# A change to a kernel

A Trainium2 kernel in raw Bass. Each change is traced through the code before it is run; then its result is given, and at the end why.

## The inputs

From the reference program:

~~~python
kernel_name = 'mk_seq_preln_d1_jaxref_r4_43890f'
_drawn_inputs = setup_inputs
def setup_inputs(seed: int=0):
    np.random.seed(seed)
    _w = jnp.asarray
    def _L0_attn_setup():
        import jax, jax.numpy as jnp
        import numpy as np
        HEADS = 32
        key = jax.random.key(seed)
        ks = jax.random.split(key, 5)
        H = 1024
        B, S = (2, 512)
        w_scale = 1.0 / np.sqrt(H)
        return {'x': jax.random.normal(ks[0], (B, S, H), dtype=jnp.float32), 'attn_qkvw': jax.random.normal(ks[1], (H, 3 * H), dtype=jnp.float32) * w_scale, 'attn_qkvb': jax.random.normal(ks[2], (3 * H,), dtype=jnp.float32) * 0.02, 'attn_ow': jax.random.normal(ks[3], (H, H), dtype=jnp.float32) * w_scale, 'attn_ob': jax.random.normal(ks[4], (H,), dtype=jnp.float32) * 0.02}
    _L0_attn_in = _L0_attn_setup()
    def _L0_ffn_setup():
        import jax, jax.numpy as jnp
        import numpy as np
        D = 1024
        F = 2752
        B, S = (4, 512)
        key = jax.random.key(seed)
        k_x, k_g, k_u, k_d = jax.random.split(key, 4)
        scale = 0.02
        return {'x': jax.random.normal(k_x, (B, S, D), dtype=jnp.float32), 'W_gate': jax.random.normal(k_g, (F, D), dtype=jnp.float32) * scale, 'W_up': jax.random.normal(k_u, (F, D), dtype=jnp.float32) * scale, 'W_down': jax.random.normal(k_d, (D, F), dtype=jnp.float32) * scale}
    _L0_ffn_in = _L0_ffn_setup()
    _d = {'L0_attn_x': _L0_attn_in['x'], 'L0_attn_attn_qkvw': _L0_attn_in['attn_qkvw'], 'L0_attn_attn_qkvb': _L0_attn_in['attn_qkvb'], 'L0_attn_attn_ow': _L0_attn_in['attn_ow'], 'L0_attn_attn_ob': _L0_attn_in['attn_ob'], 'L0_ffn_W_gate': _L0_ffn_in['W_gate'], 'L0_ffn_W_up': _L0_ffn_in['W_up'], 'L0_ffn_W_down': _L0_ffn_in['W_down']}
    _x0 = _d['L0_attn_x']
    _d['L0_attn_x'] = jax.random.normal(jax.random.fold_in(jax.random.key(seed), 1), (2, 1024, 1024), dtype=_x0.dtype)
    del _x0
    return _d
def setup_inputs(seed=0):
    import zlib
    import numpy as np
    out = dict(_drawn_inputs(seed))
    spreads = {}
    factors = {'L0_attn_attn_qkvb': 2.756, 'L0_attn_attn_ob': 2.815}
    for name, (base, spread) in spreads.items():
        noise = np.random.default_rng([zlib.crc32(name.encode()), seed]).standard_normal(out[name].shape)
        drawn = base * np.exp(spread * noise) if base else spread * noise
        out[name] = jnp.asarray(drawn.astype(out[name].dtype))
    for name, factor in factors.items():
        out[name] = (out[name] * factor).astype(out[name].dtype)
    return out
~~~

## The kernel

This version passes the check below. Parts that the changes do not touch are left out, as marked.

~~~python
import concourse.bass as bass
from concourse import mybir
from contextlib import ExitStack
B, S, H, HEADS, HD, F = 2, 1024, 1024, 32, 32, 2752
P = 128
KT = H // P
TT = S // P
NF = (F + P - 1) // P
FL = F - (NF - 1) * P
GH = 8
NG = HEADS // GH
ALL = B * HEADS
VW = 66
NPU = 5
LAG = 3
LEAD = 48
PACE = 3
AHEAD = 11
EPS = 1e-5
SCALE = HD ** -0.5
POOL_PL = (1, 4, 7, 10, 13)
NU = NF - 1
CH = NF // 2
DP = TT // 2 * B
AHEAD_G = 5
RING = 7
NW = 3 * NG
FIRST = [(0,), (1,), (2, 3), (4, 5), (6, 7)]
PARTS = [[(0, 0)], [(1, 1), (0, 1), (0, 0)], [(1, 1), (0, 1)], [(0, 1), (0, 0)], [(1, 1), (0, 1), (0, 0), (1, 0)], [(1, 0)], [(1, 1)]]
TAKEN = [0, 2, 4, 6, 8, 10, 11, 11, 11]
TAKEN_4 = [0, 2, 4, 6, 7, 9, 11, 11, 11]
PLACE = [(0, 1, 2, 3, 4, 5, 6), (1, 2, 4)]
WHOLE = (0, 3, 5, 6)
def schedule():
    steps, made, later, clock = [], {}, [], [0]
    def step(*s):
        steps.append(s)
        made[s] = clock[0]
    def defer(units, *s):
        later.append([units, s])
    follow = {}
    def due():
        clock[0] += 1
        for d in later:
            d[0] -= 1
        for d in [d for d in later if d[0] <= 0]:
            later.remove(d)
            step(*d[1])
            for units, s in follow.get(d[1][0], lambda *a: ())(*d[1][1:]):
                defer(units, *s)
    def until(*s):
        while s not in made:
            due()
# ... lines 54 to 71 left out
    def paired(n, i):
        for m in (2 * i, 2 * i + 1):
            for g in range(2):
                step("tr", n, m, g)
        step("e", n, i)
    def transposed(n, t):
        for g in range(2):
            step("tr", n, t, g)
            step("trh", n, t, g)
            step("trl", n, t, g)
    def norm(i):
        step("norm", i)
        for t in FIRST[i]:
            if t + 4 < TT:
                step("xload", t + 4)
# ... lines 87 to 100 left out
    def weighed(i):
        until(*(("wlo", i, 3) if i < NW else ("wpair", i, 3)))
    groups = []
    def bank(rest=1):
        while len(groups) >= 2 and clock[0] < made.get(groups[-2], clock[0]) + rest:
            yield None
    def past(g):
        while g >= 2 and ("ctx", GH * (g - 1) - 1, TT - 1, 1) not in made:
            yield None
    def v_group(g):
        loaded(3 * g + 1)
        weighed(3 * g)
        yield from past(g)
        for t in range(TT):
            yield from v_tile(g, t)
        loaded(3 * g + 2)
    def v_tile(g, t):
        yield from bank()
        for k in range(KT):
            step("v", g, t, k)
            if k == KT - 1:
                groups.append(("vl", g, t))
                defer(2, "vh", g, t)
            yield 1.5
# ... lines 125 to 133 left out
        for half in range(2):
# ... lines 135 to 151 left out
    def turned(t):
        while ("nready", 1, t) not in made:
            yield None
        for g in range(2):
            yield from bank(2)
            step("tr", 1, t, g)
            groups.append(("trl", 1, t, g))
            defer(1, "trh", 1, t, g)
            yield 2
        if t + 5 < TT:
            defer(2, "nload", 1, t + 5)
    def second_batch():
        defer(5, "nload", 1, 4)
        yield from turned(2)
        loaded(NW + 1)
        yield from past(NG)
        for t in range(TT):
            yield from v_tile(NG, t)
            if t + 3 < TT:
                yield from turned(t + 3)
        loaded(NW + 2)
        yield from qk_chunk(KT, 0)
        yield from qk_chunk(KT, 1)
# ... lines 175 to 232 left out
    def background():
        for b in range(B):
            if b:
                yield from second_batch()
            for c in range(1, KT):
                if c % 2 == 0:
                    yield from v_group(NG * b + c // 2)
                yield from qk_chunk(KT * b + c, 0)
                yield from qk_chunk(KT * b + c, 1)
        yield from project(0)
    def run(steps_of):
        for _ in steps_of:
            due()
    def load_stack(j):
        if j < ALL:
            while ("qk", j // 4, 1, 1, KT - 1) not in made:
                more()
            for what in range(2):
                for half in range(2):
                    until("qkst", j // 4, what, half)
            step("stack", j)
    def scores(j, t, half):
        step("a", j, t, half)
        if t == TT - 1 and half == 1:
            step("mm", j)
            defer(2, "mrow", j)
# ... lines 259 to 286 left out
    for what in range(2):
        for half in range(2):
# ... lines 289 to 291 left out
    def target(s):
        for (s0, w0), (s1, w1) in zip(marks, marks[1:]):
            if s <= s1:
                return w0 + (w1 - w0) * (s - s0) / (s1 - s0)
        return 1e9
    bg, spent = background(), 0
    def more():
        nonlocal spent
        w = next(bg)
        if w is None:
            due()
        else:
            spent += w
        return w
    def fill(s):
        nonlocal spent
        most = spent + 6
        while spent < min(target(s) + 4, most):
            w = next(bg, None)
            if w is None:
                break
            spent += w
# ... lines 314 to 324 left out
    def context(j, t, half):
        if t == 0 and half == 0:
            while ("v", j // GH, TT - 1, KT - 1) not in made:
                more()
            until("vl", j // GH, TT - 1)
        step("ctx", j, t, half)
        if t == TT - 1:
            step("u", j, half)
            if half == 1:
                defer(2, "ust", j)
                if j % 4 == 3:
                    sums.append(j // 4)
    def inverse(c):
        until("ust", 4 * c + 3)
        step("zin", c)
        defer(6 if c < B * KT - 1 else 4, "zinv", c)
    last = 2 * ALL * TT
    for u in range(last):
        j, t, half = u // 16, u // 2 % TT, u % 2
# ... lines 344 to 396 left out
def products(u):
    return 3 if u % NF == NU else 7
def operands(u):
    return 2 if u % NF == NU else 7
# ... lines 401 to 405 left out
    def then(u, q, *steps):
        follow.setdefault((u, q), []).extend(steps)
# ... lines 408 to 416 left out
    for m, at_, hi, lo in ((0, (NU - 1, 1), (NU - 1, 3), (NU - 1, 4)), (1, (NU - 1, 2), (NU - 1, 4), (NU - 1, 5)),
                           (2, (NU - 1, 4), (NU, 0), (NU, 1))):
# ... lines 419 to 421 left out
    for q, at_ in ((0, (NU, 0)), (3, (NU, 1)), (5, (NU, 2)), (6, (NU, 2))):
# ... lines 423 to 429 left out
    for f, at_ in enumerate([(late - 2, 1)] * 4 + [(late - 2, 2)] * 4 + [(late - 2, 4)] * 3):
        then(*at_, ("tload", f))
    for f, at_ in enumerate([(late - 2, q) for q in (3, 3, 4, 4, 5, 5, 6, 6)] + [(late - 1, 0), (late - 1, 0), (late - 1, 1)]):
# ... lines 433 to 456 left out
        for half, r in ((0, last - 1), (1, last)) if u % NF < NU else ((1, 1), (0, 2)):
# ... lines 458 to 512 left out
def of_v(g, t):
    return g * TT + t + 1
def of_qk(c, what, half):
    return (c * 2 + what) * 2 + half + 1
def of_tile(j, t, half):
    return (j * TT + t) * 2 + half + 1
def of_split(i):
    return 4 * (i + 1)
def of_weights_of(i):
    return ("v_wl", of_split(i)) if i < NW else (f"d_ws{i % 2}", 128 * ((i - NW) // 2 + 1))
def of_kept(i):
    return f"d_wk{i % 2}", 128 * (i // 2 + 1)
def of_wh(i, n):
    return ("a_wh", i * 4 + n + 1) if i < 2 else ("g_wh", (i - 2) * 4 + n + 1)
def of_part(c, half):
    return 2 * c + half + 1
def of_tr(n, t, g):
    return (n * TT + t) * 2 + g + 1
def of_norm(n, t):
    return n * TT + t + 1
def of_rstd(n, i=0):
    return i + 1 if n == 0 else len(FIRST) + n
def of_o(n, half):
    return 2 * n + half + 1
def of_product(u, q):
    return u // NF * (7 * NU + 3) + u % NF * 7 + q + 1
def of_operand(u, q):
    return u // NF * (7 * NU + 2) + u % NF * 7 + q + 1
def of_sum(u, n):
    return u // NF * (7 * NU + 2) + u % NF * 7 + n + 1
def of_weights(u, n):
    return u // NF * 4 * NU + u % NF * 4 + n + 1
def of_hidden(u, half):
    return 2 * u + (half if u % NF < NU else 1 - half) + 1
def of_block(b, m):
    return 2 * (7 * b + m + 1)
def of_block_of(b, q):
    return of_block(b, PLACE[b].index(q))
def block_parts(q):
    if q not in WHOLE:
        return []
    return [slice(0, 2), slice(2, 4)] if q == 0 else [slice(0, 4)]
def of_down(q, j, n=0):
    return (0, 0, DP, 2 * DP, 4 * DP, 5 * DP, 6 * DP)[q] + (2 * j + n if q == 3 else j) + 1
def of_combined(m):
    q, f = divmod(m, CH)
    return sum(CH * (len(p) - 1) for p in PARTS[:q]) + (f + 1) * (len(PARTS[q]) - 1)
def of_y_part(block, j):
    return {"x": j, "z": DP + 2 * j, "u": DP + 2 * j + 1, "y": 3 * DP + j}[block] + 1
def of_pair_hi(n, i):
    return 4 * (i + 1) if n == 2 else 16 + 6 * (i + 1)
def of_pair(n, i):
    return 4 * (i + 1) if n == 2 else 16 + 8 * (i + 1)
def on_pool(n):
    return n % 16 in POOL_PL and n // 16 < ALL - 1
def pool_lows(n):
    heads = min(n // 16, ALL - 1)
    return heads * len(POOL_PL) + (sum(m < n % 16 for m in POOL_PL) if heads < ALL - 1 else 0)
class Line:
    def __init__(self, engine, sems):
        self.engine, self.sems, self.passed = engine, sems, {}
    def wait_ge(self, name, n):
        if n > self.passed.get(name, 0):
            self.passed[name] = n
            self.engine.wait_ge(self.sems[name], n)
SEMS = ["d_const", "d_idt", "d_w", "g_wh", "a_wh", "v_wl", "p_tr", "a_xh", "v_xl", "v_st", "v_var", "a_sd", "v_rq", "v_n", "d_s", "v_ss",
        "p_v", "a_vh", "v_vl", "p_qk", "a_qh", "v_ql", "d_stg0", "d_stg1", "d_st0", "d_st1", "d_st2",
        "p_a", "v_mx", "v_mm", "p_m", "v_mh", "v_ml", "d_m0", "d_m1", "p_st", "a_p", "a_ph", "g_pl", "v_pl", "p_pv",
        "a_u", "d_u0", "d_u1", "d_z0", "d_z1", "v_r", "d_r0", "d_r1", "d_c0", "d_c1", "g_cs", "v_cs", "a_ch", "v_cl", "d_cs",
        "d_o", "d_os", "a_oh", "v_ol", "d_bo", "d_ct0", "d_ct1", "d_ct2", "d_xr0", "d_xr1", "d_xr2", "g_xr", "p_o", "v_o", "v_os",
        "d_ys0", "d_ys1", "d_ys2", "a_e", "v_e", "d_bs", "a_bh", "v_bl", "d_g0", "d_g1", "g_s", "a_gh", "v_gl",
        "p_g", "a_x", "v_po", "a_sl", "v_h", "g_hs", "v_ms", "g_t", "a_th", "v_tl", "a_sh", "v_sl", "a_dx", "v_dp", "g_y", "d_out", "p_y", "v_one"] + [f"d_x{t}" for t in range(4)] + [f"d_t{i}" for i in range(CH)] + [f"d_a{q}" for q in range(7)]
SEMS += [f"d_wo{half}{n}" for half in range(2) for n in range(2)]
SEMS += ["d_wk0", "d_wk1", "d_ws0", "d_ws1", "d_bk"] + [f"d_b{q}" for q in range(7)] + [f"d_h{i}" for i in range(3)] + [f"d_yi{i}" for i in range(4)] + [f"d_n{t}" for t in range(TT)]
def program(nc, x, wqkv, bqkv, wo, bo, wgu, wt, wd, ident, out):
    f32, f32r = mybir.dt.float32, mybir.dt.float32r
    ALU, ACT, AX = mybir.AluOpType, mybir.ActivationFunctionType, mybir.AxisListType
    ctx = ExitStack()
    with ctx:
        s = {name: ctx.enter_context(nc.semaphore(name)) for name in SEMS}
        ps = [ctx.enter_context(nc.psum_tensor(f"ps{i}", [P, 512], f32)) for i in range(8)]
        def sb(name, shape, dt=f32):
            return ctx.enter_context(nc.sbuf_tensor(name, shape, dt))
        base = -(-nc.sbuf_base // 32) * 32
        xh = sb("xh", [P, KT, S], f32r)
        xl = sb("xl", [P, KT, S], f32r)
        idt = sb("idt", [P, P])
        bqkv_c = sb("bqkv_c", [P, 3 * KT])
        mv = sb("mv", [P, 4, TT, 2])
        st6 = sb("st6", [P, TT, 12])
        rs = sb("rs", [P, 4, TT])
        rq = sb("rq", [P, 4, TT])
        mx = sb("mx", [P, 2, TT, 2])
        mm = sb("mm", [P, 2, TT])
        zt = [sb(f"zt{i}", [P, HD]) for i in range(2)]
        zone = nc.sbuf_base + (base - nc.sbuf_base) % 1024
        def at(name, kb, shape, dt=f32, start=None):
            return nc.alloc_sbuf_tensor_at(name, shape, dt, offset=(zone if start is None else start) + int(1024 * kb))
        wh = at("wh", 0, [P, 2, KT, 256], f32r)
        wl = at("wl", 16, [P, 2, KT, 256], f32r)
        wraw = at("wraw", 32, [P, KT, 256])
        stg = [at(f"stg{i}", 40 + 4 * i, [P, 2, 512], f32r) for i in range(2)]
        qst = [at(f"qst{i}", 48 + 8 * i, [98, S], f32r) for i in range(3)]
        kst = [at(f"kst{i}", 52 + 8 * i, [98, S], f32r) for i in range(3)]
        pu = [at(f"pu{i}", 72 + 4 * i, [P, 512]) for i in range(NPU)]
        pl = [at(f"pl{i}", 72 + 4 * i, [P, 512], f32r) for i in range(NPU)]
        ph = [at(f"ph{i}", 74 + 4 * i, [P, 512], f32r) for i in range(NPU)]
        uu = [at(f"uu{i}", 92 + 4 * i, [65, S]) for i in range(2)]
        mh = at("mh", 100, [TT, 2, P], f32r)
        ml = at("ml", 101, [TT, 2, P], f32r)
        vt = [at(f"vt{i}", (102, 118.5)[i], [P, TT, GH, VW], f32r) for i in range(2)]
        ca, cb, cr = ([at(f"{n}{i}", (135, 72)[i] + k, [P, 512]) for i in range(2)] for n, k in (("ca", 0), ("cb", 2), ("cr", 4)))
        ch, cl = ([at(f"{n}{i}", (135, 72)[i] + k, [P, 512], f32r) for i in range(2)] for n, k in (("ch", 2), ("cl", 4)))
        ln_x = [at(f"ln_x{i}", 80 + 4 * i, [P, H]) for i in range(4)]
        ln_n = [at(f"ln_n{i}", (40, 44, 120, 124)[i], [P, H]) for i in range(4)]
        ln_s = at("ln_s", 141, [P, H])
        turn = {1: [at(f"turn1_{t}", (145, 149, 141, 40, 44)[t % 5], [P, H]) for t in range(TT)],
                2: [at(f"turn2_{t}", 64 + 4 * (t % 2), [P, H]) for t in range(TT)],
                3: [at(f"turn3_{t}", 64 + 4 * (t % 2), [P, H]) for t in range(TT)]}
        ct = [at(f"ct{i}", (0, 8, 24)[i], [P, 2, KT, P], f32r) for i in range(3)]
        xr = [at(f"xr{i}", (145, 149, 44)[i], [P, H]) for i in range(3)]
        oraw, olo = (at(n, 141, [P, 2, 256], dt) for n, dt in (("oraw", f32), ("olo", f32r)))
        ohi = at("ohi", 143, [P, 2, 256], f32r)
        bo_b = at("bo_b", 141, [P, H])
        eb = [at(f"eb{q}", 48 + 2 * q, [P, 4, P]) for q in range(7)]
# ... lines 638 to 663 left out
        def internal(name, shape):
            return nc.dram_tensor(name, shape, f32, kind="Internal").ap()
# ... lines 666 to 676 left out
        plan = schedule()
        def halves(half):
            return slice(512 * half, 512 * half + 512)
        def tile_of(t):
            return slice(P * t, P * t + P)
        def tile_at(m):
            return 4 * (m % 2) + m // 2
        def tr_bank(n, t, g):
            return ps[4 * (n - 2) + 2 * (t % 2) + g]
        def last_use(u, q):
            return of_product(u, q if u % NF < NU else q + 1)
        split_order = [(u, q) for u in range(B * NF) for q in range(operands(u))]
        def ring_free(n):
            return last_use(*split_order[n - RING]) if n >= RING else 0
        def bank_read(n):
            b, r = divmod(n, 7 * NU + 3)
            u, q = b * NF + min(r // 7, NU), r - 7 * min(r // 7, NU)
            if q == 0:
                return "a_x", u + 1
            return "v_po", of_sum(u, q - 1 if q < 3 or u % NF == NU else q)
        def gu_operand(u, q):
            raw, (s0, s1) = graw[u % 2], gs[u % 2]
            if u % NF == NU:
                return raw[:, 0, 4 * q:4 * q + 4, :]
            return (raw[:, 0, 0:4, :], s1[:, :, :], raw[:, 1, 0:4, :], s0[:, :, :], raw[:, 1, 4:8, :], raw[:, 0, 4:8, :], s1[:, :, :])[q]
        def block_raw(b, m):
            return (braw if b else whole)[PLACE[b][m]]
        def parts_of(n, i):
            return [eb[q][:, :, :] if n == 3 else whole[q][:, :, tile_of(i)] for q in range(7)]
        def block_free(b, q):
            return of_product(NF * b - 2, q) if q in (1, 2, 4) else of_product(NF * b - 1, {0: 0, 3: 1, 6: 1, 5: 2}[q])
        def slice_free(m):
            u = B * NF - 1
            return of_product(u - 1, (1, 1, 1, 1, 2, 2, 2, 2, 4, 4, 4)[m]) if m < CH else of_product(u, 2)
        def slice_loads(m):
            return sum(len(PARTS[q]) for q in range(m // CH + 1))
        def slice_temps(m):
            return tt[(m - CH) % 3]
        def down_read(v):
            q, j = divmod(v, DP)
            return ("v_dp", of_down(q, j, 1)) if q else ("a_dx", j + 1)
        def pe_program(e):
# ... lines 719 to 721 left out
            def product3(dst, ah, al, bh, bl, k, last):
                e.matmul(dst, ah, bh, start=(k == 0), stop=False)
                e.matmul(dst, al, bh, start=False, stop=False)
                return e.matmul(dst, ah, bl, start=False, stop=last)
            for what, *at_ in plan:
                if what == "tr":
# ... lines 728 to 739 left out
                    else:
# ... lines 741 to 744 left out
                        elif n == 2:
                            pe.wait_ge("a_ph", of_tile(ALL - 1, TT - 1, 1))
                            pe.wait_ge("v_mx", of_tile(ALL - 1, TT - 1, 1))
                            pe.wait_ge("v_ml", ALL)
                        else:
# ... lines 750 to 769 left out
                    i = product3(ps[6 + nb][:, 0:256], xh[:, k, z], xl[:, k, z], wh[:, w, k, :], wl[:, w, k, :], k, k == KT - 1)
                    if k == KT - 1:
                        i.then_inc(s["p_v"], 1)
                elif what == "qk":
                    c, kind, half, k = at_
                    u = 3 * (c // 2) + 1 + kind
                    if k == 0:
                        nb = groups % 2
                        groups += 1
                        pe.wait_ge(*of_weights_of(u))
                        pe.wait_ge("v_xl", of_tr(c // KT, TT - 1, 1))
                        pe.wait_ge(*freed[nb])
                        freed[nb] = ("v_ql", of_qk(c, kind, half))
                    cols, z = tile_of(c % 2), halves(half)
                    i = product3(ps[6 + nb][:, :], wh[:, u % 2, k, cols], wl[:, u % 2, k, cols], xh[:, k, z], xl[:, k, z], k, k == KT - 1)
                    if k == KT - 1:
                        i.then_inc(s["p_qk"], 1)
                elif what == "a":
                    j, t, half = at_
                    n = scored % 2
                    scored += 1
                    pe.wait_ge(f"d_st{j % 3}", 96 * (j // 3 + 1))
                    pe.wait_ge(*a_free[n])
                    a_free[n] = ("v_mx", of_tile(j, t, half))
                    e.matmul(ps[2 + n][:, :], qst[j % 3][0:96, tile_of(t)], kst[j % 3][0:96, halves(half)],
                             start=True, stop=True).then_inc(s["p_a"], 1)
                elif what == "mrow":
                    j, = at_
                    n = scored % 2
                    scored += 1
                    pe.wait_ge("v_mm", j + 1)
                    pe.wait_ge(*a_free[n])
                    a_free[n] = ("v_ml", j + 1)
                    e.transpose(ps[2 + n][0:TT, 0:P], mm[:, j % 2, :], idt[:, :]).then_inc(s["p_m"], 1)
                elif what == "p":
                    j, t, half = at_
                    n = of_tile(j, t, half)
                    if t == 0:
                        pe.wait_ge(f"d_m{j % 2}", 32 * (j // 2 + 1))
                        pe.wait_ge("v_one", 5)
                    pe.wait_ge("a_ph", n - 2)
                    e.matmul(ps[(n - 1) % 2][:, :], kst[j % 3][:, tile_of(t)], qst[j % 3][:, halves(half)],
                             start=True, stop=True).then_inc(s["p_st"], 1)
                elif what == "ctx":
                    j, t, half = at_
                    n = of_tile(j, t, half)
                    bk, sl = ps[4 + half], (n - 1) % NPU
                    vv = vt[j // GH % 2][:, t, j % GH, 0:65]
                    if t == 0:
                        pe.wait_ge("a_u", 2 * (j - 1) + half + 1)
                        pe.wait_ge("v_vl", of_v(j // GH, TT - 1))
                    pe.wait_ge("a_ph", n)
                    e.matmul(bk[0:65, :], vv, ph[sl][:, :], start=(t == 0), stop=False)
                    if on_pool(n - 1):
                        pe.wait_ge("g_pl", pool_lows(n))
                    else:
                        pe.wait_ge("v_pl", n - pool_lows(n))
                    e.matmul(bk[0:65, :], vv, pl[sl][:, :], start=False, stop=(t == TT - 1)).then_inc(s["p_pv"], 1)
                elif what == "o":
                    n, half, k = at_
                    sl, z = n % 3, halves(half)
                    if k == 0:
                        nb = groups % 2
                        groups += 1
                        pe.wait_ge(f"d_ct{sl}", 32 * (n // 3 + 1))
                        pe.wait_ge(*freed[nb])
                        freed[nb] = ("v_o", of_o(n, half))
                    pe.wait_ge(f"d_wo{half}{k // 4}", 64)
                    i = product3(ps[6 + nb][:, :], ct[sl][:, 0, k, :], ct[sl][:, 1, k, :], xh[:, k, z], xl[:, k, z], k, k == KT - 1)
                    if k == KT - 1:
                        i.then_inc(s["p_o"], 1)
                elif what == "g":
                    u, q = at_
                    n, b = of_product(u, q) - 1, u // NF
                    bk = ps[n % 4]
                    if n >= 4:
                        pe.wait_ge(*bank_read(n - 4))
                    else:
                        pe.wait_ge("a_e", of_pair_hi(2, 3))
# ... lines 849 to 853 left out
                    for i, (w, x_) in enumerate(terms):
# ... lines 855 to 859 left out
                        for k in range(4):
# ... lines 861 to 864 left out
                            m = product3(bk[:, :], gh[sl][:, k, :], gl[sl][:, k, :], bh[x_][:, k, :], bl[x_][:, k, :], 4 * i + k,
                                         4 * i + k == 4 * len(terms) - 1)
                    m.then_inc(s["p_g"], 1)
                elif what == "y":
                    v, = at_
# ... lines 870 to 876 left out
                    else:
                        pe.wait_ge("a_e", of_pair_hi(3, 3))
                        pe.wait_ge("v_e", of_pair(3, 3))
                    pe.wait_ge("v_sl", v + 1)
                    for f in range(CH):
                        m = CH * q + f
                        pe.wait_ge("v_tl", m + 1)
                        a, z = m % (2 * CH), v % 3
                        i = product3(bk[:, :], sh[z][:, f, :], sl_[z][:, f, :], th[a][:, :], tl[a][:, :], f, f == CH - 1)
                    i.then_inc(s["p_y"], 1)
        def act_program(e):
            act = Line(e, s)
            for what, *at_ in plan:
# ... lines 890 to 902 left out
                elif what == "trh":
# ... lines 904 to 910 left out
                    act.wait_ge("p_tr", of_tr(n, t, g))
                    e.activation(xh[:, 4 * g:4 * g + 4, tile_of(t)], bk[:, :].rearrange("p (k c) -> p k c", k=4), ACT.Copy).then_inc(s["a_xh"], 1)
                elif what == "vh":
                    g, t = at_
                    act.wait_ge("p_v", of_v(g, t))
                    if g >= 2:
                        act.wait_ge("p_pv", of_tile(GH * (g - 1) - 1, TT - 1, 1))
                    else:
                        act.wait_ge("p_tr", of_tr(0, TT - 1, 1) if g else 0)
                    src = ps[6 + bank_of["v", g, t]][:, 0:256].rearrange("p (h d) -> p h d", d=HD)
                    e.activation(vt[g % 2][:, t, :, 0:HD], src, ACT.Copy).then_inc(s["a_vh"], 1)
                elif what == "qh":
                    c, kind, half = at_
# ... lines 924 to 927 left out
                    act.wait_ge("p_tr", of_tr(c // KT, TT - 1, 1))
                    act.wait_ge(f"d_stg{sl}", 32 * ((n - 1) // 2))
                    bias = bqkv_c[:, KT * kind + c % KT:KT * kind + c % KT + 1]
                    e.activation(stg[sl][:, 0, :], ps[6 + bank_of["qk", c, kind, half]][:, :], ACT.Identity, bias=bias).then_inc(s["a_qh"], 1)
                elif what == "ones":
                    act.wait_ge("v_n", of_norm(0, TT - 1))
# ... lines 934 to 943 left out
                    act.wait_ge("p_pv", of_tile(j, TT - 1, half))
# ... lines 945 to 1022 left out
                elif what == "tsp":
                    m, = at_
                    a = m % (2 * CH)
                    act.wait_ge(f"d_t{m % CH}", 16 * slice_loads(m))
                    if len(PARTS[m // CH]) > 1:
                        act.wait_ge("g_t", of_combined(m))
                    e.activation(th[a][:, :], traw[a][:, :], ACT.Copy).then_inc(s["a_th"], 1)
                elif what == "y":
                    v, = at_
                    if v < DP:
                        act.wait_ge("p_y", v + 1)
                        act.wait_ge("v_bl", of_block(1, 2))
                        e.activation(blocks["x"][v][:, :], ps[(v + 4) % 8][:, :], ACT.Copy).then_inc(s["a_dx"], 1)
        def dve_program(e):
            dve = Line(e, s)
# ... lines 1038 to 1053 left out
            for what, *at_ in plan:
                if what == "norm":
                    i, = at_
                    tiles = FIRST[i]
                    for t in tiles:
                        dve.wait_ge(f"d_x{t % 4}", 16 * (t // 4 + 1))
                        for h in range(2):
                            e.bn_stats(st6[:, t, 6 * h:6 * h + 6], ln_x[t % 4][:, halves(h)]).then_inc(s["v_st"], 1)
                            stat += 1
                    dve.wait_ge("v_st", stat)
# ... lines 1064 to 1073 left out
                elif what in ("sstat", "ostat"):
# ... lines 1075 to 1082 left out
                    for h in at_[1:] or range(2):
                        e.bn_stats(st6[:, t, 6 * h:6 * h + 6], src[:, halves(h)]).then_inc(s["v_st"], 1)
                        stat += 1
                    if at_[1:] != (0,):
# ... lines 1087 to 1108 left out
                elif what == "wlo":
                    i, n = at_
                    sl, z = i % 2, slice(2 * n, 2 * n + 2)
                    dve.wait_ge(*of_wh(i, n))
                    e.tensor_tensor(wl[:, sl, z], wraw[:, z, :], wh[:, sl, z], ALU.subtract).then_inc(s["v_wl"], 1)
                elif what == "vl":
                    g, t = at_
                    dve.wait_ge("a_vh", of_v(g, t))
                    src = ps[6 + bank_of["v", g, t]][:, 0:256].rearrange("p (h d) -> p h d", d=HD)
                    hi, lo = vt[g % 2][:, t, :, 0:HD], vt[g % 2][:, t, :, HD:2 * HD]
                    e.tensor_tensor(lo, src, hi, ALU.subtract).then_inc(s["v_vl"], 1)
                elif what == "ql":
                    c, kind, half = at_
                    n = of_qk(c, kind, half)
                    sl = (n - 1) % 2
                    dve.wait_ge("a_qh", n)
                    bias = bqkv_c[:, KT * kind + c % KT:KT * kind + c % KT + 1]
                    e.scalar_tensor_tensor(stg[sl][:, 1, :], ps[6 + bank_of["qk", c, kind, half]][:, :], bias, stg[sl][:, 0, :],
                                           ALU.add, ALU.subtract).then_inc(s["v_ql"], 1)
                elif what == "ones":
                    dve.wait_ge("p_tr", of_tr(0, TT - 1, 1))
                    for i in range(3):
                        e.memset(kst[i][96:98, :].bitcast(f32), -1.0).then_inc(s["v_one"], 1)
                    for i in range(2):
                        e.memset(vt[i][:, :, :, 64:65].bitcast(f32), 1.0).then_inc(s["v_one"], 1)
                elif what == "a":
                    j, t, half = at_
                    dve.wait_ge("p_a", of_tile(j, t, half))
                    e.reduce_max(mx[:, j % 2, t, half:half + 1], ps[2 + bank_of["a", j, t, half]][:, :], AX.X).then_inc(s["v_mx"], 1)
                elif what == "mm":
                    j, = at_
                    dve.wait_ge("v_mx", of_tile(j, TT - 1, 1))
                    e.reduce_max(mm[:, j % 2, :], mx[:, j % 2, :, :], AX.X).then_inc(s["v_mm"], 1)
                elif what == "mrow":
                    j, = at_
                    bk = ps[2 + bank_of["mrow", j]]
                    dve.wait_ge("p_m", j + 1)
                    dve.wait_ge(f"d_m{j % 2}", 32 * (j // 2))
                    e.tensor_copy(mh[:, j % 2, :], bk[0:TT, 0:P]).then_inc(s["v_mh"], 1)
                    dve.wait_ge("v_mh", j + 1)
                    e.tensor_tensor(ml[:, j % 2, :], bk[0:TT, 0:P], mh[:, j % 2, :], ALU.subtract).then_inc(s["v_ml"], 1)
                elif what == "pl":
                    j, t, half = at_
                    n = of_tile(j, t, half)
                    sl = (n - 1) % NPU
                    if not on_pool(n - 1):
                        dve.wait_ge("a_ph", n)
                        e.tensor_tensor(pl[sl][:, :], pu[sl][:, :], ph[sl][:, :], ALU.subtract).then_inc(s["v_pl"], 1)
                elif what == "zinv":
                    c, = at_
# ... lines 1159 to 1178 left out
                elif what == "osum":
# ... lines 1180 to 1182 left out
                    dve.wait_ge("g_xr", n + 1)
                    e.tensor_tensor(xr[n % 3][:, z], ps[6 + bank_of["o", n, half]][:, :], xr[n % 3][:, z], ALU.add).then_inc(s["v_o"], 1)
                elif what == "e":
                    n, i = at_
# ... lines 1187 to 1217 left out
                elif what == "g":
# ... lines 1219 to 1222 left out
                    bk = ps[(n - 1) % 4]
                    dve.wait_ge("p_g", n)
                    if u % NF == NU:
                        dve.wait_ge("a_x", u + 1)
                        if q == 1:
                            dve.wait_ge("v_h", of_hidden(u - 1, 1))
                            dve.wait_ge("g_hs", 4 * (u // 2))
                            for i, (to, a) in enumerate(((gy[u % 2], 5), (gz[u % 2], 4))):
                                dve.wait_ge(f"d_a{a}", 16 * (u // 2))
                                e.memset(to[0:P - FL, :], 0.0).then_inc(s["v_ms"], 1)
                        to = (gu, gx)[q - 1]
                        e.tensor_tensor(to[:, :], bk[:, :], gx[:, :], ALU.add).then_inc(s["v_po"], 1)
                    elif q == 1:
                        dve.wait_ge("a_x", u + 1)
                        dve.wait_ge("v_h", of_hidden(u - 1, 1) if u else 0)
                        e.tensor_tensor(gu[:, :], bk[:, :], gx[:, :], ALU.add).then_inc(s["v_po"], 1)
                    elif q == 2:
                        dve.wait_ge("v_po", of_sum(u, 0))
                        if u >= 2:
                            dve.wait_ge("g_hs", 4 * (u // 2))
                            dve.wait_ge(f"d_a{5 * (u % 2)}", 16 * (u // 2))
                            dve.wait_ge("d_a4", 16 * (u // 2))
                        else:
                            dve.wait_ge(f"d_ys{1 - u}", 16 * (5 + u))
                        e.tensor_tensor(gy[u % 2][:, :], bk[:, :], gu[:, :], ALU.add).then_inc(s["v_po"], 1)
                    elif q == 3:
                        dve.wait_ge("v_po", of_sum(u, 1))
                        e.tensor_tensor(gz[u % 2][:, :], bk[:, :], gy[u % 2][:, :], ALU.add).then_inc(s["v_po"], 1)
                        e.tensor_tensor(gu[:, :], bk[:, :], gu[:, :], ALU.add).then_inc(s["v_po"], 1)
                    elif q == 4:
                        dve.wait_ge("v_po", of_sum(u, 2))
                        e.scalar_tensor_tensor(gy[u % 2][:, :], bk[:, :], -1.0, gy[u % 2][:, :], ALU.mult, ALU.add).then_inc(s["v_po"], 1)
                    elif q == 5:
                        e.tensor_tensor(gx[:, :], bk[:, :], gx[:, :], ALU.add).then_inc(s["v_po"], 1)
                    else:
                        dve.wait_ge("v_po", of_sum(u, 3))
                        e.tensor_tensor(gu[:, :], bk[:, :], gu[:, :], ALU.add).then_inc(s["v_po"], 1)
                elif what == "mul":
                    u, half = at_
                    w = slice(0 if u % NF < NU else P - FL, P)
                    gate, up = (gx, gu)[half], (gy, gz)[half][u % 2]
                    dve.wait_ge("a_sl", of_hidden(u, half))
                    if u % NF < NU:
                        dve.wait_ge("v_po", of_sum(u, 4 if half == 0 else 2))
                    e.tensor_tensor(up[w, :], up[w, :], gate[w, :], ALU.mult).then_inc(s["v_h"], 1)
                elif what == "hsp":
                    v, = at_
                    dve.wait_ge("a_sh", v + 1)
                    e.tensor_tensor(sl_[v % 3][:, :, :], sraw[v % 3][:, :, :], sh[v % 3][:, :, :], ALU.subtract).then_inc(s["v_sl"], 1)
                elif what == "tsp":
                    m, = at_
                    a = m % (2 * CH)
                    dve.wait_ge("a_th", m + 1)
                    e.tensor_tensor(tl[a][:, :], traw[a][:, :], th[a][:, :], ALU.subtract).then_inc(s["v_tl"], 1)
                elif what == "y":
                    v, = at_
# ... lines 1279 to 1282 left out
                    x_, u_, y_, z_ = (blocks[n][j] for n in "xuyz")
                    dve.wait_ge("p_y", v + 1)
                    if q == 1:
                        dve.wait_ge("a_dx", j + 1)
                        e.tensor_tensor(u_[:, :], bk[:, :], x_[:, :], ALU.add).then_inc(s["v_dp"], 1)
                    elif q == 2:
                        dve.wait_ge("v_dp", of_down(1, j))
                        e.tensor_tensor(y_[:, :], bk[:, :], u_[:, :], ALU.add).then_inc(s["v_dp"], 1)
                    elif q == 3:
                        dve.wait_ge("v_dp", of_down(2, j))
                        e.tensor_tensor(z_[:, :], bk[:, :], y_[:, :], ALU.add).then_inc(s["v_dp"], 1)
                        e.tensor_tensor(u_[:, :], bk[:, :], u_[:, :], ALU.add).then_inc(s["v_dp"], 1)
                    elif q == 4:
                        e.scalar_tensor_tensor(y_[:, :], bk[:, :], -1.0, y_[:, :], ALU.mult, ALU.add).then_inc(s["v_dp"], 1)
                    elif q == 5:
                        dve.wait_ge("g_y", of_y_part("x", j))
                        e.tensor_tensor(x_[:, :], bk[:, :], x_[:, :], ALU.add).then_inc(s["v_dp"], 1)
                    else:
                        dve.wait_ge("g_y", of_y_part("u", j))
                        e.tensor_tensor(u_[:, :], bk[:, :], u_[:, :], ALU.add).then_inc(s["v_dp"], 1)
        def pool_program(e):
            pool = Line(e, s)
            for what, *at_ in plan:
                if what == "whi" and at_[0] >= 2:
                    i, n = at_
                    sl, z = i % 2, slice(2 * n, 2 * n + 2)
                    pool.wait_ge("d_w", 16 * (i + 1))
                    pool.wait_ge(*of_kept(i - 2))
                    g, kind = divmod(i - 2, 3)
                    if kind == 0:
                        pool.wait_ge("p_v", of_v(g, TT - 1))
                    else:
                        pool.wait_ge("p_qk", of_qk(2 * g + 1, kind - 1, 1))
                    e.tensor_scalar(wh[:, sl, z], wraw[:, z, :], 1.0, 0.0, ALU.mult, ALU.add).then_inc(s["g_wh"], 1)
                elif what == "pl":
                    j, t, half = at_
                    n = of_tile(j, t, half)
                    sl = (n - 1) % NPU
                    if on_pool(n - 1):
                        pool.wait_ge("a_ph", n)
                        e.tensor_tensor(pl[sl][:, :], pu[sl][:, :], ph[sl][:, :], ALU.subtract).then_inc(s["g_pl"], 1)
                elif what == "cdiv":
                    c, half = at_
                    n = of_part(c, half)
                    if n < 2 * B * KT - 1:
                        pool.wait_ge("d_c0", 96 * n)
                        e.tensor_tensor(ca[0][:, :], ca[0][:, :], cb[0][:, :], ALU.add).then_inc(s["g_cs"], 1)
                        pool.wait_ge("g_cs", 2 * n - 1)
                        e.tensor_tensor(ca[0][:, :], ca[0][:, :], cr[0][:, :], ALU.mult).then_inc(s["g_cs"], 1)
                elif what == "xbo":
                    n, = at_
                    pool.wait_ge(f"d_xr{n % 3}", 16 * (n // 3 + 1))
                    pool.wait_ge("d_bo", 16)
                    e.tensor_tensor(xr[n % 3][:, :], xr[n % 3][:, :], bo_b[:, :], ALU.add).then_inc(s["g_xr"], 1)
                elif what == "gs":
                    u, = at_
                    if u % NF < NU:
                        a11, a21, a22 = (graw[u % 2][:, kind, 4 * k:4 * k + 4, :] for kind, k in ((0, 0), (1, 0), (1, 1)))
                        s0, s1 = (gs[u % 2][n][:, :, :] for n in range(2))
                        pool.wait_ge(f"d_g{u % 2}", 16 * (u // 2 + 1))
                        if u >= 2:
                            pool.wait_ge("v_gl", of_operand(u - 2, operands(u - 2) - 1))
                        elif u:
                            pool.wait_ge("g_xr", B * TT)
                        else:
                            pool.wait_ge("d_cs", 32 * of_part(B * KT - 1, 1))
                        e.tensor_tensor(s0, a21, a22, ALU.add).then_inc(s["g_s"], 1)
                        pool.wait_ge("g_s", of_weights(u, 0))
                        e.tensor_tensor(a21, a11, a21, ALU.subtract).then_inc(s["g_s"], 1)
                        e.tensor_tensor(s1, s0, a11, ALU.subtract).then_inc(s["g_s"], 1)
                elif what == "gs4":
                    u, = at_
                    s1 = gs[u % 2][1][:, :, :]
                    pool.wait_ge("g_s", of_weights(u, 2))
                    pool.wait_ge("v_gl", of_operand(u, 1))
                    e.tensor_tensor(s1, graw[u % 2][:, 0, 4:8, :], s1, ALU.subtract).then_inc(s["g_s"], 1)
                elif what == "hs":
# ... lines 1360 to 1362 left out
                    for half in range(2):
                        pool.wait_ge("v_h", of_hidden(2 * g + 1, half))
                    pool.wait_ge("v_ms", 2 * (g // CH + (g % CH == CH - 1)))
                    if g == 0:
                        pool.wait_ge("v_bl", of_block(0, 6))
                    for q in (3, 2, 1, 6):
                        pool.wait_ge(f"d_a{q}", 16 * g)
                    e.tensor_tensor(s1, z0, z1, ALU.add).then_inc(s["g_hs"], 1)
                    e.tensor_tensor(s3, y0, z0, ALU.subtract).then_inc(s["g_hs"], 1)
                    pool.wait_ge("g_hs", 4 * g + 1)
                    e.tensor_tensor(s2, s1, y0, ALU.subtract).then_inc(s["g_hs"], 1)
                    pool.wait_ge("g_hs", 4 * g + 3)
                    e.tensor_tensor(s4, y1, s2, ALU.subtract).then_inc(s["g_hs"], 1)
                elif what == "tadd":
                    m, = at_
                    q, a = m // CH, m % (2 * CH)
                    pool.wait_ge(f"d_t{m % CH}", 16 * slice_loads(m))
                    done = of_combined(m - 1)
                    for n in range(1, len(PARTS[q])):
                        if n > 1:
                            pool.wait_ge("g_t", done + n - 1)
                        op = ALU.add if n == 2 else ALU.subtract
                        e.tensor_tensor(traw[a][:, :], traw[a][:, :], slice_temps(m)[n - 1][:, :], op).then_inc(s["g_t"], 1)
                elif what == "yadd":
                    block, j = at_
                    n = of_y_part(block, j) - 1
                    pool.wait_ge(f"d_yi{n % 4}", 16 * (n // 4 + 1))
                    pool.wait_ge("v_dp", of_down(*{"x": (1, j), "z": (3, j), "u": (3, j, 1), "y": (4, j)}[block]))
                    to = blocks[block][j]
                    e.tensor_tensor(to[:, :], to[:, :], yb[n % 4][:, :], ALU.add).then_inc(s["g_y"], 1)
        def sp_program(e):
            sp = Line(e, s)
            def copy(dst, src, name):
                dst, src = (a.bitcast(f32) if a.dtype == f32r else a for a in (dst, src))
                e.dma_start(dst, src).then_inc(s[name], 16)
            for what, *at_ in plan:
# ... lines 1399 to 1410 left out
                elif what == "nload":
# ... lines 1412 to 1420 left out
                    else:
# ... lines 1422 to 1425 left out
                        else:
                            sp.wait_ge("d_cs", 32 * of_part(B * KT - 1, 1))
                            sp.wait_ge("p_st", of_tile(ALL - 1, TT - 1, 1))
                            sp.wait_ge("p_a", of_tile(ALL - 1, TT - 1, 1))
                            sp.wait_ge("p_pv", of_tile(ALL - 1, TT - 1, 1))
                            for i in range(2):
                                sp.wait_ge(f"d_u{i}", 48 * ALL // 2)
# ... lines 1433 to 1460 left out
                    else:
                        sp.wait_ge("p_qk", of_qk(2 * g + 1, kind - 1, 1))
                    for part, to in enumerate((wh, wl)):
                        copy(to[:, i % 2, z], w_d[part, i - NW, :, z, :], f"d_ws{i % 2}")
                elif what == "qkst":
                    c, kind, half = at_
                    n = of_qk(c, kind, half)
                    sl = (n - 1) % 2
                    sp.wait_ge("v_ql", n)
                    for part in range(2):
                        copy((q_d, k_d)[kind][part, tile_of(c), halves(half)], stg[sl][:, part, :], f"d_stg{sl}")
                elif what == "stack":
                    j, = at_
                    m = of_qk(j // 4, 1, 1)
                    sp.wait_ge("d_stg0", 32 * (m // 2))
                    sp.wait_ge("d_stg1", 32 * (m // 2))
                    sp.wait_ge("p_st", of_tile(j - 3, TT - 1, 1) if j >= 3 else 0)
                    rows = slice(HD * j, HD * j + HD)
                    for r, (qp, kp) in enumerate(((0, 0), (0, 1), (1, 0))):
                        copy(qst[j % 3][HD * r:HD * r + HD, :], q_d[qp, rows, :], f"d_st{j % 3}")
                        copy(kst[j % 3][HD * r:HD * r + HD, :], k_d[kp, rows, :], f"d_st{j % 3}")
                elif what == "mst":
                    j, = at_
                    sp.wait_ge("v_ml", j + 1)
                    copy(qst[j % 3][96:97, :], mh[:, j % 2, :], f"d_m{j % 2}")
                    copy(qst[j % 3][97:98, :], ml[:, j % 2, :], f"d_m{j % 2}")
                elif what == "ust":
                    j, = at_
                    sp.wait_ge("a_u", 2 * (j + 1))
                    copy(c_d[0, HD * j:HD * j + HD, :], uu[j % 2][0:HD, :], f"d_u{j % 2}")
                    copy(c_d[1, HD * j:HD * j + HD, :], uu[j % 2][HD:2 * HD, :], f"d_u{j % 2}")
                    copy(z_d[j:j + 1, :], uu[j % 2][64:65, :], f"d_u{j % 2}")
                elif what == "zin":
                    c, = at_
                    for i in range(2):
                        sp.wait_ge(f"d_u{i}", 48 * (4 * c + 4) // 2)
                    sp.wait_ge(f"d_r{c % 2}", 16 * (c // 2))
                    copy(zt[c % 2][:, :], z_d[4 * c:4 * c + 4, :].rearrange("h (a n) -> (h a) n", n=HD), f"d_z{c % 2}")
                elif what == "rst":
                    c, = at_
                    sp.wait_ge("v_r", c + 1)
                    copy(r_d[4 * c:4 * c + 4, :].rearrange("h (a n) -> (h a) n", n=HD), zt[c % 2][:, :], f"d_r{c % 2}")
                elif what == "cin":
# ... lines 1504 to 1507 left out
                    if i:
                        sp.wait_ge("p_pv", of_tile(ALL - 1, TT - 1, 1))
                    else:
                        sp.wait_ge("d_cs", 32 * (n - 1))
# ... lines 1512 to 1584 left out
                elif what == "bload":
                    q, = at_
                    sp.wait_ge("d_bs", 176 * 4)
                    sp.wait_ge("p_g", block_free(1, q))
                    if q not in WHOLE:
                        copy(braw[q][:, :, :], b_d[:, q, :, :], f"d_b{q}")
# ... lines 1591 to 1660 left out
                    copy(out[b, tile_of(i + t), halves(nh)], blocks[block][j][:, :], "d_out")
# ... lines 1662 to 1681 left out
def kernel(L0_attn_x, L0_attn_attn_qkvw, L0_attn_attn_qkvb, L0_attn_attn_ow, L0_attn_attn_ob,
# ... lines 1683 to 1689 left out
    def rows_first(w):
        return c(w.reshape(-1, P, KT, P).transpose(0, 3, 2, 1))
# ... lines 1692 to 1703 left out
    args = [nc.dram_tensor(f"in_{n}", a.shape, mybir.dt.from_np(a.dtype), kind="ExternalInput").ap() for n, a in arrays.items()]
    args.append(nc.dram_tensor("out_0", (B, S, H), mybir.dt.float32, kind="ExternalOutput").ap())
# ... lines 1706 to 1709 left out
~~~

## The check

Each version is built for the chip and then run in the instruction-level simulator with its race detector on. The run must end, and the outputs must be finite and agree with the reference within bounds. A version can fail by a data race, a semaphore race, a deadlock, NaN or inf, wrong values, a read of memory that it has not written, or a refusal by the build. The simulator fills memory that was never written with NaN and refuses most reads of bytes that still belong to an earlier tile.

## Change 1, to the kernel above

~~~diff
--- before.py
+++ after.py
@@ -612,8 +612,8 @@
         wl = at("wl", 16, [P, 2, KT, 256], f32r)
         wraw = at("wraw", 32, [P, KT, 256])
         stg = [at(f"stg{i}", 40 + 4 * i, [P, 2, 512], f32r) for i in range(2)]
-        qst = [at(f"qst{i}", 48 + 8 * i, [98, S], f32r) for i in range(3)]
-        kst = [at(f"kst{i}", 52 + 8 * i, [98, S], f32r) for i in range(3)]
+        qst = [at(f"qst{i}", 48 + 8 * i, [P, S], f32r) for i in range(3)]
+        kst = [at(f"kst{i}", 52 + 8 * i, [P, S], f32r) for i in range(3)]
         pu = [at(f"pu{i}", 72 + 4 * i, [P, 512]) for i in range(NPU)]
         pl = [at(f"pl{i}", 72 + 4 * i, [P, 512], f32r) for i in range(NPU)]
         ph = [at(f"ph{i}", 74 + 4 * i, [P, 512], f32r) for i in range(NPU)]
@@ -788,10 +788,11 @@
                     j, t, half = at_
                     n = scored % 2
                     scored += 1
-                    pe.wait_ge(f"d_st{j % 3}", 96 * (j // 3 + 1))
+                    pe.wait_ge(f"d_st{j % 3}", 112 * (j // 3) + 96)
+                    pe.wait_ge("v_one", 9)
                     pe.wait_ge(*a_free[n])
                     a_free[n] = ("v_mx", of_tile(j, t, half))
-                    e.matmul(ps[2 + n][:, :], qst[j % 3][0:96, tile_of(t)], kst[j % 3][0:96, halves(half)],
+                    e.matmul(ps[2 + n][:, :], qst[j % 3][:, tile_of(t)], kst[j % 3][:, halves(half)],
                              start=True, stop=True).then_inc(s["p_a"], 1)
                 elif what == "mrow":
                     j, = at_
@@ -806,7 +807,7 @@
                     n = of_tile(j, t, half)
                     if t == 0:
                         pe.wait_ge(f"d_m{j % 2}", 32 * (j // 2 + 1))
-                        pe.wait_ge("v_one", 5)
+                        pe.wait_ge("v_one", 11)
                     pe.wait_ge("a_ph", n - 2)
                     e.matmul(ps[(n - 1) % 2][:, :], kst[j % 3][:, tile_of(t)], qst[j % 3][:, halves(half)],
                              start=True, stop=True).then_inc(s["p_st"], 1)
@@ -1127,6 +1128,10 @@
                                            ALU.add, ALU.subtract).then_inc(s["v_ql"], 1)
                 elif what == "ones":
                     dve.wait_ge("p_tr", of_tr(0, TT - 1, 1))
+                    for i in range(3):
+                        e.memset(qst[i][96:P, :].bitcast(f32), 0.0).then_inc(s["v_one"], 1)
+                        e.memset(kst[i][96:P, :].bitcast(f32), 0.0).then_inc(s["v_one"], 1)
+                    dve.wait_ge("v_one", 6)
                     for i in range(3):
                         e.memset(kst[i][96:98, :].bitcast(f32), -1.0).then_inc(s["v_one"], 1)
                     for i in range(2):
@@ -1479,6 +1484,9 @@
                     for r, (qp, kp) in enumerate(((0, 0), (0, 1), (1, 0))):
                         copy(qst[j % 3][HD * r:HD * r + HD, :], q_d[qp, rows, :], f"d_st{j % 3}")
                         copy(kst[j % 3][HD * r:HD * r + HD, :], k_d[kp, rows, :], f"d_st{j % 3}")
+                    if j >= 3:
+                        sp.wait_ge("v_one", 6)
+                        copy(qst[j % 3][96:98, :], qst[j % 3][98:100, :], f"d_st{j % 3}")
                 elif what == "mst":
                     j, = at_
                     sp.wait_ge("v_ml", j + 1)
~~~

### Trace

1. Hunks in order.
- Allocation: `qst[i]` and `kst[i]` grow from 98 to 128 partitions; offsets 48+8i and 52+8i KiB and the 4 KiB row are unchanged.
- PE "a": the `d_st{j % 3}` target becomes `112 * (j // 3) + 96`, a wait `v_one` ≥ 9 is added, and the contraction covers all 128 rows.
- PE "p": the `v_one` target goes from 5 to 11; the operand slices read the same but now span 128 rows.
- DVE "ones": six zero memsets of rows 96..127 of qst and kst, a self-wait `v_one` ≥ 6, then the old five memsets.
- SP "stack": for j ≥ 3, a wait `v_one` ≥ 6 and a seventh DMA, rows 98:100 to rows 96:98 of `qst[j % 3]`, on `d_st`.

2. Space and aliasing. Each row is 1024 × 4 = 4096 bytes, so qst0 is 48..52, kst0 52..56, up to kst2 68..72 KiB. The per-partition ranges do not grow; only partitions 98..127 of the same ranges are claimed. Among the printed names, `stg` ends at 48, `pu[0]` begins at 72, `ln_n` at 44 ends at 48, and `ln_x` begins at 80. Those that share 48..72 are `eb`, `turn` 2 and `turn` 3, which belong to the late phase. Names on lines 638 to 663 are left out.

3. Late reuse: do `turn2`/`turn3` writes wait for the newly read rows? The printed nload branch waits `d_cs`, `p_st` of the last tile, `p_a` of the last tile and `p_pv`. The wider reads are in those same score and "p" matmuls, so the same counts cover partitions 98..127. Stack's extra read of rows 98:100 finishes before `d_st` releases "a", hence before `p_a`. These loads are ordered after it.

4. `v_one` count. "ones" increments 2 × 3 = 6 for the zero memsets, 3 for the -1.0 rows (7..9), and 2 for the vt columns (10, 11). The total is 11, matching "p". "a" at 9 gets zeros and -1.0 rows. Could 9 be reached with a zero memset missing? Each memset on VectorE increments on its own completion, VectorE is strict FIFO as the Trainium skill's TensorE page states, and the self-wait separates the first six from the rest. Counts 6, 9 and 11 are all covered by one engine's increments.

5. DVE overlap: zeros go to `kst[i][96:P]`, then -1.0 goes to `kst[i][96:98]`, a write over a write. `dve.wait_ge("v_one", 6)` stands between them, and `dve.passed` holds no earlier `v_one` value in the printed code that would suppress it. No sharing with the stack DMAs occurs either: those write rows 0..95. The memsets start at partition 96, have 32 partitions, and write SBUF as float32 through the same bitcast used for the old rows. A memset has no input, so the quadrant hang needing two SBUF inputs does not arise.

6. Does the new "a" wait make a cycle? "ones" on DVE waits `p_tr` ≥ of_tr(0, 7, 1) = 16, the last transpose of batch 0. "a" of j = 0 needs its stack, which needs `qkst` of chunk 0, which needs `p_qk`; the PE waits `v_xl` ≥ of_tr(0, 7, 1) before that. So the transposes precede on the PE. The only danger is "ones" standing after the first DVE "a" in the plan. The line placing "ones" is left out. The name, the ACT branch waiting on `v_n` for norm 0, and the `p_tr` wait all point to start-up work; nothing printed shows a cycle.

7. `d_st` arithmetic. Slot 0: j = 0 posts six DMAs, 96. j = 3 posts seven, reaching 208; the target is 112 × 1 + 96 = 208. For j = 30, 112 × 10 + 96 = 1216, and the posted total is 96 + 10 × 112 = 1216. For slot 0's last, j = 63: 112 × 21 + 96 = 2448, equal to the posted total. Can j + 3's increments fill j's count? Stack j + 3 waits `p_st` of the last tile of j, after PE has passed "a" of j. No mixing, and each wait asks for the whole count of its stack's DMAs (six for j < 3, seven for j ≥ 3), as the DMA page of the Trainium skill demands.

8. Values in "a". Rows 0..95 are as before. Rows 98..127 are zero times zero. Rows 96, 97 of kst hold -1.0, so qst rows 96, 97 must be zero. For j = 0, 1, 2 they come from the memset. For j = 3, `mst(0)` had left the maxima there; the new DMA copies zeros from rows 98:100. Those source rows are written only by the memset: stack writes 0..95, mst 96 and 97. So the product adds zero for every j.

9. Reset against older accesses. The DMA at j = 3 overwrites rows that "p" of j = 0 reads. SP waits `p_st` ≥ of_tile(0, 7, 1) = 16, the last "p" of head 0. That matmul followed `d_m0` ≥ 32, so `mst(0)` had landed. For j = 4, slot 1, `p_st` ≥ 32 covers head 1, and its "p" waited `d_m1`. Both the write-after-read and write-after-write are ordered. The source read needs the memset: `v_one` ≥ 6, remembered after j = 3, covers all later j.

10. Is `mst(j)` now racing the wider read in "a"? It writes qst rows 96, 97 while previously "a" did not read them. `mst` waits `v_ml` ≥ j + 1; the DVE "mrow" waits `p_m`; the transpose waits `v_mm` ≥ j + 1; "mm" waits `v_mx` ≥ of_tile(j, 7, 1); each reduce waits `p_a` of its tile. All sixteen score matmuls have completed. The reset DMA is ordered as well, since "a" waited for `d_st`. For j < 3 the zero memset precedes by `v_one` ≥ 9 on the same chain.

11. Rows read by "p". `kst[j % 3][:, ...]` and `qst[j % 3][:, ...]` now read 98..127, all written by the memset, with `v_one` ≥ 11 before the first trip. Rows 96, 97 hold -1.0 against `mh`, `ml`, waited by `d_m`. The result is the old one plus zeros. The raised target also keeps vt's ones column ordered before "ctx", as 5 did.

12. Operand legality. Contraction is 128, output 128 × 512 float32, one bank each, same banks and semaphores as before. The new DMA is SBUF to SBUF, two partitions of 4096 bytes, bitcast to float32 on both sides by `copy`; source and destination rows are disjoint. Two partitions only mean few DMA engines, which costs speed.

13. Forecast. The riskiest new access is the score matmul's read of qst rows 96, 97 between a reset and the next `mst`; `112 * (j // 3) + 96` closes the front, and the `p_a` to `v_ml` chain closes the back. The remaining doubt is the unseen plan position of "ones" and any unseen buffer in 48..72 KiB. The version is expected to pass.

Verdict before the run: it passes the check (chance of passing: 89 in 100).

### Result

The version passed the check. It also gave the right result on a Trainium2 chip.

## Why change 1 passed

A near version failed with a data race:

~~~text
RaceCondition: Serialization hazard (Pool instruction with Q7 core 6 writing SBUF partitions 96-111 then Pool instruction with Q7 core 0 writing SBUF partitions 96-111): the earlier instruction is Pool instruction #22 and engine Pool is only synchronized with Pool instructions through #20 when the current instruction issues; two Q7 cores both reading, or both writing, the same 16 SBUF partitions at the same time can corrupt data and hang the Pool engine (seen on trn2 hardware). Make the Pool engine wait for the earlier instruction's completion before it issues the current one.
Earlier instruction:
[cut]
~~~

From that version to this one (the hunks that bear on the fault; 3 others are left out):

~~~diff
--- before.py
+++ after.py
@@ -789,7 +789,6 @@
                     n = scored % 2
                     scored += 1
-                    pe.wait_ge(f"d_st{j % 3}", 96 * (j // 3 + 1))
+                    pe.wait_ge(f"d_st{j % 3}", 112 * (j // 3) + 96)
                     pe.wait_ge("v_one", 9)
-                    pe.wait_ge("g_qz", j - 2)
                     pe.wait_ge(*a_free[n])
                     a_free[n] = ("v_mx", of_tile(j, t, half))
@@ -1323,8 +1320,4 @@
                         pool.wait_ge("p_qk", of_qk(2 * g + 1, kind - 1, 1))
                     e.tensor_scalar(wh[:, sl, z], wraw[:, z, :], 1.0, 0.0, ALU.mult, ALU.add).then_inc(s["g_wh"], 1)
-                elif what == "stack" and at_[0] >= 3:
-                    j, = at_
-                    pool.wait_ge("p_st", of_tile(j - 3, TT - 1, 1))
-                    e.memset(qst[j % 3][96:98, :].bitcast(f32), 0.0).then_inc(s["g_qz"], 1)
                 elif what == "pl":
                     j, t, half = at_
@@ -1492,4 +1485,7 @@
                         copy(qst[j % 3][HD * r:HD * r + HD, :], q_d[qp, rows, :], f"d_st{j % 3}")
                         copy(kst[j % 3][HD * r:HD * r + HD, :], k_d[kp, rows, :], f"d_st{j % 3}")
+                    if j >= 3:
+                        sp.wait_ge("v_one", 6)
+                        copy(qst[j % 3][96:98, :], qst[j % 3][98:100, :], f"d_st{j % 3}")
                 elif what == "mst":
                     j, = at_
~~~

The score matmul now reads rows 96..127, and `kst` holds -1.0 in rows 96 and 97, so `qst` rows 96 and 97 must be zero whenever "a" reads them. For j ≥ 3 they still hold the maxima that `mst` left. `copy(qst[j % 3][96:98, :], qst[j % 3][98:100, :], f"d_st{j % 3}")` clears them: its source is written only by the zero memset, it follows `sp.wait_ge("p_st", ...)` for head j - 3, and `112 * (j // 3) + 96` makes "a" wait for all seven DMAs.

The near version cleared those rows with a Pool memset on `qst[j % 3][96:98, :]`, waiting only on `p_st`. The message names a write by core 6 of partitions 96-111, then a write by core 0 of the same partitions, with Pool synchronized only through #20 while the earlier instruction is #22. Counted from start partition 96, the memset's core 0 owns 96-111; the earlier is likely a full-height Pool operation, where core 6 owns 96-111. Nothing made Pool wait for it. The rule comes from the message. Here the reset is an SP DMA, so no Pool instruction starting at partition 96 stands in the printed code.

The trace in hindsight. The forecast was right. Steps 7 to 10 decided it: the `d_st` count, the zero source rows, and the order of reset, "a" and `mst`. Recounted: slot 0 posts 96, then 208, 1216 at j = 30, and 2448 at j = 63; `v_one` reaches 6 + 3 + 2 = 11. Steps 5 and 8 say that the stack DMAs write rows 0..95, which is false for the new seventh copy: for j ≥ 3 it writes `qst` rows 96 and 97 and reads rows 98 and 99, all zeroed by the memset, and `v_one` ≥ 6 orders it after that memset, as step 9 says. Step 6 rested on the left-out place of "ones", and steps 2 and 3 on unseen buffers; the pass settles that "ones" makes no cycle and that no race arises in 48..72 KiB under the simulated schedule. The trace did not weigh which engine performs the reset, which is where the near version failed.

To carry over. When a small clear of a few partitions is placed on Pool, check its start partition against neighbouring Pool instructions, since cores are counted from that start and two cores can then meet on the same 16 partitions without a wait. When the clear is a DMA, check that its count joins the consumer's full semaphore target.
